# A change to a kernel

A Trainium2 kernel in Tile for eight cores. Each change is traced through the code before it is run; then its result is given, and at the end why.

## The inputs

From the reference program:

~~~python
kernel_name = 'mk_recurrent_d1_jaxref_r8_4da4af'
~~~

The reference program's inputs, by name, type and shape, before any split over the cores:

~~~text
L0_attn_x: bfloat16 [8, 512, 128]
L0_attn_Wkqv: bfloat16 [4, 128, 384]
L0_attn_Wm1: bfloat16 [4, 128, 256]
L0_attn_bm1: bfloat16 [4, 256]
L0_attn_Wm2: bfloat16 [4, 128, 128]
L0_attn_bm2: bfloat16 [4, 128]
L0_attn_gn_g: bfloat16 [4, 128]
L0_attn_gn_b: bfloat16 [4, 128]
L0_attn_Wf1: bfloat16 [4, 128, 256]
L0_attn_bf1: bfloat16 [4, 256]
L0_attn_Wf2: bfloat16 [4, 256, 128]
L0_attn_bf2: bfloat16 [4, 128]
L0_attn_ln_g: bfloat16 [4, 128]
L0_attn_ln_b: bfloat16 [4, 128]
L0_ffn_gate_w: bfloat16 [128, 8]
L0_ffn_w1: bfloat16 [8, 128, 512]
L0_ffn_b1: bfloat16 [8, 512]
L0_ffn_w2: bfloat16 [8, 512, 128]
L0_ffn_b2: bfloat16 [8, 128]
~~~

## The kernel

This version passes the check below.

~~~python
import numpy as np
import ml_dtypes
import concourse.bass as bass
import concourse.tile as tile
from concourse import mybir
from concourse.kernels.custom_comms.mesh import tile_mesh_allgather_device
from contextlib import ExitStack
BF = mybir.dt.bfloat16
FH = mybir.dt.float16
F32 = mybir.dt.float32
AF = mybir.ActivationFunctionType
OP = mybir.AluOpType
AX = mybir.AxisListType
L, S, D, NT, E = 4, 512, 128, 4, 8
ZS = 1.0 / 256.0
PS = 1.0 / 256.0
LATER = -20000
def input_shard_spec():
    return {"L0_attn_x": (("core_a", "core_b", "hbm"), None, None)}
def kernel(tc: tile.TileContext, ins: dict, outs: list) -> None:
    nc = tc.nc
    out = outs[0]
    V, A, P, T = nc.vector, nc.scalar, nc.gpsimd, nc.tensor
    eye = np.eye(128, dtype=np.float32)
    one = np.ones((128, 128), np.float32)
    cb_np = np.concatenate([eye, one, one / 65536.0, one / 128.0], 1).astype(ml_dtypes.bfloat16)
    epc = np.full((128, 1), np.sqrt(128 * 1e-5), np.float32)
    ch_np = np.concatenate([eye, np.triu(one) * ZS, eye - 1.0 / 128.0, np.ones((128, 256)), epc, np.zeros((128, 1))], 1).astype(np.float16)
    tok = np.arange(512, dtype=np.float32).reshape(4, 128).T
    rn_np = (1.0 + np.sqrt(tok)) * np.sqrt(128.0) * ZS
    desc_np = np.tile(np.arange(8, 0, -1, dtype=np.float32)[None, :], (128, 4))
    cf_np = np.concatenate([rn_np, np.full((128, 4), -0.5), np.full((128, 4), 1e-5), desc_np], 1).astype(np.float32)
    cb_d = nc.inline_tensor(cb_np, name="cb_d")
    ch_d = nc.inline_tensor(ch_np, name="ch_d")
    cf_d = nc.inline_tensor(cf_np, name="cf_d")
    EPSM = float(1e-5 * PS * PS)
    with ExitStack() as es:
        cp = es.enter_context(tc.sbuf_pool(name="const", bufs=1))
        wk = es.enter_context(tc.sbuf_pool(name="work", bufs=2))
        sm = es.enter_context(tc.sbuf_pool(name="small", bufs=4))
        dr = es.enter_context(tc.tile_pool(name="dr", bufs=1, space=bass.MemoryType.DRAM))
        ps = es.enter_context(tc.psum_pool(name="ps", bufs=6))
        pm = es.enter_context(tc.psum_pool(name="pm", bufs=2))
        def pst(shape, dt=F32, name="c"):
            return ps.tile(shape, dt, tag="c", name=name)
        def pmt(shape, dt=F32, name="m"):
            return pm.tile(shape, dt, tag="m", name=name)
        X = cp.tile([128, 4, 128], BF, name="X")
        nc.sync.dma_start(out=X[:], in_=ins["L0_attn_x"][0].rearrange("(t p) d -> p t d", p=128))
        cf = cp.tile([128, cf_np.shape[1]], F32, name="cf")
        nc.sync.dma_start(out=cf[:], in_=cf_d[:])
        ch = cp.tile([128, ch_np.shape[1]], FH, name="ch")
        nc.sync.dma_start(out=ch[:], in_=ch_d[:])
        cb = cp.tile([128, 512], BF, name="cb")
        nc.sync.dma_start(out=cb[:], in_=cb_d[:])
        wkqv = cp.tile([128, L, 384], BF, name="wkqv")
        nc.sync.dma_start(out=wkqv[:], in_=ins["L0_attn_Wkqv"].rearrange("l d f -> d l f"))
        wm1 = cp.tile([128, L, 256], BF, name="wm1")
        nc.sync.dma_start(out=wm1[:], in_=ins["L0_attn_Wm1"].rearrange("l d f -> d l f"))
        R = cp.tile([128, 128], BF, name="R")
        rows, r0 = {}, 0
        for nm in ["L0_attn_gn_g", "L0_attn_gn_b", "L0_attn_bf2", "L0_attn_ln_g", "L0_attn_ln_b", "L0_attn_bm2"]:
            P.dma_start(out=R[r0 : r0 + 4, :], in_=ins[nm][:, :])
            rows[nm] = r0
            r0 += 4
        NR = r0
        bm1r = cp.tile([1, L, 256], BF, name="bm1r")
        P.dma_start(out=bm1r[:], in_=ins["L0_attn_bm1"][:, :].unsqueeze(0))
        bm2r = cp.tile([1, L, 128], BF, name="bm2r")
        nc.sync.dma_start(out=bm2r[:], in_=ins["L0_attn_bm2"][:, :].unsqueeze(0))
        bf1r = cp.tile([1, L, 256], BF, name="bf1r")
        nc.sync.dma_start(out=bf1r[:], in_=ins["L0_attn_bf1"][:, :].unsqueeze(0))
        gw = cp.tile([128, 8], BF, name="gw")
        nc.sync.dma_start(out=gw[:], in_=ins["L0_ffn_gate_w"][:, :])
        wm2 = cp.tile([128, L, 128], BF, name="wm2")
        nc.sync.dma_start(out=wm2[:], in_=ins["L0_attn_Wm2"].rearrange("l d f -> d l f"))
        wf1 = cp.tile([128, L, 256], BF, name="wf1")
        nc.sync.dma_start(out=wf1[:], in_=ins["L0_attn_Wf1"].rearrange("l d f -> d l f"))
        wf2 = cp.tile([128, L, 2, 128], BF, name="wf2")
        nc.sync.dma_start(out=wf2[:], in_=ins["L0_attn_Wf2"].rearrange("l (h p) d -> p l h d", p=128))
        lgB = cp.tile([128, L, 128], BF, name="lgB")
        nc.sync.dma_start(out=lgB[:], in_=ins["L0_attn_ln_g"][:, :].partition_broadcast(128))
        lbB = cp.tile([128, L, 128], BF, name="lbB")
        nc.sync.dma_start(out=lbB[:], in_=ins["L0_attn_ln_b"][:, :].partition_broadcast(128))
        w1 = cp.tile([128, E, 128, 4], BF, name="w1")
        nc.sync.dma_start(out=w1[:].rearrange("p e f c -> p e (f c)"), in_=ins["L0_ffn_w1"].rearrange("e d f -> d e f"))
        w2 = cp.tile([128, E, 4, 128], BF, name="w2")
        nc.sync.dma_start(out=w2[:].rearrange("p e c d -> p e (c d)"), in_=ins["L0_ffn_w2"].rearrange("e (p c) d -> p e (c d)", p=128))
        b1r = cp.tile([8, 128, 4], BF, name="b1r")
        nc.sync.dma_start(out=b1r[:].rearrange("e f c -> e (f c)"), in_=ins["L0_ffn_b1"][:, :])
        b2r = cp.tile([8, 128], BF, name="b2r")
        nc.sync.dma_start(out=b2r[:], in_=ins["L0_ffn_b2"][:, :])
        identb, onesb, invN, inv128 = (cb[:, i * 128 : (i + 1) * 128] for i in range(4))
        ident, upper, cent = (ch[:, i * 128 : (i + 1) * 128] for i in range(3))
        ones1 = ch[0:1, 384:640]
        epsc = ch[0:1, 640:641]
        rn, nhalf, epst = cf[:, 0:4], cf[:, 4:8], cf[:, 8:12]
        desc = cf[:, 12:44].rearrange("p (t e) -> p t e", e=8)
        def rsqrt(dst, src, n):
            P.tensor_tensor(out=dst, in0=src, in1=nhalf[:, 0:n], op=OP.pow)
        mv0 = cp.tile([128, 4, 2], F32, name="mv0")
        for t in range(4):
            st = sm.tile([128, 6], F32, name="st0")
            V.bn_stats(out=st[:], in_=X[:, t, :])
            V.bn_aggr(out=mv0[:, t, :], in_=st[:])
        ve0 = sm.tile([128, 4], F32, name="ve0")
        V.tensor_tensor(out=ve0[:], in0=mv0[:, :, 1], in1=epst, op=OP.add)
        rstd0 = cp.tile([128, 4], F32, name="rstd0")
        rsqrt(rstd0[:], ve0[:], 4)
        def new_h():
            h = wk.tile([128, 4, 132], FH, name="htok")
            P.memset(h[:, :, 128:129], 1.0)
            return h
        htok = new_h()
        xnT = cp.tile([128, 512], FH, name="xnT")
        for hf in range(2):
            tp = pst([128, 2, 128], FH, "tp")
            for k in range(2):
                t = 2 * hf + k
                V.tensor_scalar(out=htok[:, t, 0:128], in0=X[:, t, :], scalar1=mv0[:, t, 0:1], scalar2=rstd0[:, t : t + 1], op0=OP.subtract, op1=OP.mult)
                T.transpose(tp[:, k, :], htok[:, t, 0:128], ident)
            A.activation(out=xnT[:, hf * 256 : hf * 256 + 256], in_=tp[:].rearrange("p t d -> p (t d)"), func=AF.Copy)
        pt_ps = pmt([128, 64], BF, "pt_ps")
        T.transpose(pt_ps[:, 0:NR], R[0:NR, :], identb[0:NR, 0:NR])
        PT = cp.tile([128, 32], F32, name="PT")
        V.tensor_copy(out=PT[:, 0:NR], in_=pt_ps[:, 0:NR])
        def par(nm, i):
            return PT[:, rows[nm] + i : rows[nm] + i + 1]
        AT, W1f, W2h, Wbar, Wf2c, bfr, gbb, b2c = [], [], [], [], [], [], [], []
        def prep_a(l):
            tpw = pmt([128, 3, 128], BF, "tpw")
            for i in range(3):
                T.transpose(tpw[:, i, :], wkqv[:, l, i * 128 : (i + 1) * 128], identb)
            wT = wk.tile([128, 3, 128], BF, name="wT")
            A.activation(out=wT[:], in_=tpw[:], func=AF.Copy)
            fold = pmt([128, 384], F32, "fold")
            T.matmul(fold[:, 0:128], lhsT=wT[:, 1, :], rhs=wT[:, 0, :], start=True, stop=True)
            T.matmul(fold[:, 128:384], lhsT=wT[:, 2, :], rhs=wm1[:, l, :], start=True, stop=True)
            fw = cp.tile([128, 384], FH, name=f"fw{l}")
            A.activation(out=fw[:], in_=fold[:], func=AF.Copy)
            AT.append(fw[:, 0:128])
            W1f.append(fw[:, 128:384])
        def prep_b(l):
            h2 = cp.tile([128, 128], BF, name=f"w2h{l}")
            ws = sm.tile([128, 1], F32, name="ws")
            V.tensor_scalar(out=h2[:], in0=wm2[:, l, :], scalar1=0.5, scalar2=0.0, op0=OP.mult, op1=OP.add, accum_out=ws[:])
            W2h.append(h2)
            wb = cp.tile([128, 128], BF, name=f"wb{l}")
            V.tensor_scalar(out=wb[:], in0=invN, scalar1=ws[:], scalar2=None, op0=OP.mult)
            Wbar.append(wb)
            rs = sm.tile([128, 2], F32, name="rs")
            V.tensor_reduce(out=rs[:], in_=wf2[:, l, :, :], axis=AX.X, op=OP.add)
            V.tensor_scalar(out=rs[:], in0=rs[:], scalar1=1.0 / 128, scalar2=None, op0=OP.mult)
            wc = cp.tile([128, 2, 128], FH, name=f"wf2c{l}")
            for h in range(2):
                V.tensor_scalar(out=wc[:, h, :], in0=wf2[:, l, h, :], scalar1=rs[:, h : h + 1], scalar2=None, op0=OP.subtract)
            Wf2c.append(wc)
            cc = cp.tile([128, 2], BF, name=f"b2c{l}")
            V.tensor_copy(out=cc[:, 0:1], in_=par("L0_attn_bf2", l))
            V.tensor_scalar(out=cc[:, 1:2], in0=par("L0_attn_bm2", l), scalar1=PS, scalar2=None, op0=OP.mult)
            b2c.append(cc)
            bp = pmt([1, 256], F32, "bp")
            T.matmul(bp[:], lhsT=cc[:, 0:1], rhs=wf1[:, l, :], start=True, stop=True)
            br = cp.tile([1, 256], FH, name=f"bfr{l}")
            V.tensor_tensor(out=br[:], in0=bf1r[:, l, :], in1=bp[:], op=OP.subtract)
            bfr.append(br)
            g = cp.tile([128, 1], F32, name=f"gbb{l}")
            V.tensor_tensor(out=g[:], in0=par("L0_attn_gn_b", l), in1=par("L0_attn_bf2", l), op=OP.add)
            gbb.append(g)
        b2s = cp.tile([1, L, 128], BF, name="b2s")
        V.tensor_scalar(out=b2s[:], in0=bm2r[:], scalar1=PS, scalar2=None, op0=OP.mult)
        prep_a(0)
        prep_b(0)
        fin = {}
        def evac(eng, dst, src):
            if eng is A:
                A.activation(out=dst, in_=src, func=AF.Copy)
            else:
                V.tensor_copy(out=dst, in_=src)
        def layer(l, hT, htok):
            last = l == L - 1
            HS = [slice(0, 256), slice(256, 512)]
            qT = wk.tile([128, 512], FH, name="qT")
            for hf in range(2):
                qp = pst([128, 256], F32, "qp")
                T.matmul(qp[:], lhsT=AT[l], rhs=hT[:, HS[hf]], start=True, stop=True)
                evac(A if hf == 0 else V, qT[:, HS[hf]], qp[:])
            Hp = pst([128, 3, 129], F32, "Hp")
            Hs = wk.tile([128, 3, 132], FH, name="Hs")
            for c in range(3):
                for t in range(c + 1):
                    T.matmul(Hp[:, c, :], lhsT=htok[:, t, 0:128], rhs=htok[:, t, 0:129], start=(t == 0), stop=(t == c))
            A.activation(out=Hs[:, :, 0:129], in_=Hp[:], func=AF.Copy, scale=ZS)
            hb = wk.tile([128, 512], FH, name="hb")
            for hf in range(2):
                V.tensor_scalar(out=hb[:, HS[hf]], in0=hT[:, HS[hf]], scalar1=gbb[l][:], scalar2=None, op0=OP.add)
            sT = wk.tile([128, 4, 128], FH, name="sT")
            for hf in range(2):
                sp = pst([128, 2, 128], F32, "sp")
                for k in range(2):
                    t = 2 * hf + k
                    sl = slice(t * 128, (t + 1) * 128)
                    T.matmul(sp[:, k, :], lhsT=hT[:, sl], rhs=qT[:, sl], start=True, stop=True)
                V.tensor_tensor(out=sT[:, 2 * hf : 2 * hf + 2, :], in0=sp[:], in1=upper.unsqueeze(1).to_broadcast([128, 2, 128]), op=OP.mult)
            zs = wk.tile([128, 4, 128], FH, name="zs")
            rT = wk.tile([128, 512], FH, name="rT")
            for hf in range(2):
                tq = pst([128, 2], F32, "tq")
                zp = pst([128, 2, 128], F32, "zp")
                for dst, c0, c1 in ((tq, 128, 129), (zp, 0, 128)):
                    for k in range(2):
                        t = 2 * hf + k
                        sl = slice(t * 128, (t + 1) * 128)
                        o = dst[:, k, :] if dst is zp else dst[:, k : k + 1]
                        if t:
                            T.matmul(o, lhsT=qT[:, sl], rhs=Hs[:, t - 1, c0:c1], start=True, stop=False)
                        T.matmul(o, lhsT=sT[:, t, :], rhs=htok[:, t, c0:c1], start=(t == 0), stop=True)
                c1_ = sm.tile([128, 2], F32, name="c1")
                V.tensor_tensor(out=c1_[:], in0=tq[:], in1=rn[:, 2 * hf : 2 * hf + 2], op=OP.max)
                cc = sm.tile([128, 2], F32, name="cc")
                V.scalar_tensor_tensor(out=cc[:], in0=tq[:], scalar=-1.0, in1=c1_[:], op0=OP.mult, op1=OP.max)
                rc = sm.tile([128, 2], F32, name="rc")
                V.reciprocal(out=rc[:], in_=cc[:])
                evac(A, zs[:, 2 * hf : 2 * hf + 2, :], zp[:])
                rp = pst([128, 2, 128], F32, "rp")
                for k in range(2):
                    t = 2 * hf + k
                    dg = wk.tile([128, 128], FH, name="dg", bufs=4)
                    V.tensor_scalar(out=dg[:], in0=ident, scalar1=rc[:, k : k + 1], scalar2=None, op0=OP.mult)
                    T.matmul(rp[:, k, :], lhsT=zs[:, t, :], rhs=dg[:], start=True, stop=True)
                evac(A if hf == 0 else V, rT[:, HS[hf]], rp[:].rearrange("p k i -> p (k i)"))
            pp = wk.tile([128, 512], FH, name="pp")
            pacc = sm.tile([128, 2], F32, name="pacc")
            pab = sm.tile([128, 2], BF, name="pab")
            ea = sm.tile([128, 2], F32, name="ea")
            eab = sm.tile([128, 2], BF, name="eab")
            mps = []
            mm = pst([128, 2], F32, "mm")
            for hf in range(2):
                ap_ = pst([128, 256], F32, "ap_")
                gp = pst([128, 256], F32, "gp")
                g2 = pst([128, 256], F32, "g2")
                for dst, h in ((ap_, 0), (gp, 1), (g2, 1)):
                    T.matmul(dst[:], lhsT=bm1r[:, l, h * 128 : h * 128 + 128], rhs=ones1, start=True, stop=False)
                for dst, h in ((ap_, 0), (gp, 1), (g2, 1)):
                    T.matmul(dst[:], lhsT=W1f[l][:, h * 128 : h * 128 + 128], rhs=rT[:, HS[hf]], start=False, stop=True)
                ab = wk.tile([128, 256], FH, name="ab")
                A.activation(out=ab[:], in_=ap_[:], func=AF.Copy, scale=PS)
                th = wk.tile([128, 256], FH, name="th")
                A.activation(out=th[:], in_=gp[:], func=AF.Tanh, scale=0.5)
                w = wk.tile([128, 256], FH, name="w")
                V.tensor_tensor(out=w[:], in0=g2[:], in1=ab[:], op=OP.mult)
                V.scalar_tensor_tensor(out=pp[:, HS[hf]], in0=th[:], scalar=1.0, in1=w[:], op0=OP.add, op1=OP.mult, accum_out=pacc[:, hf : hf + 1])
            for hf in range(2):
                mp = pst([128, 256], F32, "mp")
                T.matmul(mp[:], lhsT=b2s[:, l, :], rhs=ones1, start=True, stop=False)
                T.matmul(mp[:], lhsT=W2h[l][:], rhs=pp[:, HS[hf]], start=False, stop=True)
                mps.append(mp)
                sq = wk.tile([128, 256], BF, name="sq")
                A.activation(out=sq[:], in_=mp[:], func=AF.Square, accum_out=ea[:, hf : hf + 1])
            V.tensor_copy(out=pab[:], in_=pacc[:])
            T.matmul(mm[:, 0:1], lhsT=inv128, rhs=b2c[l][:, 1:2], start=True, stop=False)
            for hf in range(2):
                T.matmul(mm[:, 0:1], lhsT=Wbar[l][:], rhs=pab[:, hf : hf + 1], start=False, stop=(hf == 1))
            ms = sm.tile([128, 2], F32, name="ms")
            V.tensor_copy(out=ms[:, 0:1], in_=mm[:, 0:1])
            V.tensor_scalar(out=ms[:, 1:2], in0=ms[:, 0:1], scalar1=ms[:, 0:1], scalar2=EPSM, op0=OP.mult, op1=OP.subtract)
            V.tensor_copy(out=eab[:], in_=ea[:])
            m2 = pst([128, 1], F32, "m2")
            for hf in range(2):
                T.matmul(m2[:], lhsT=invN, rhs=eab[:, hf : hf + 1], start=(hf == 0), stop=(hf == 1))
            vv = sm.tile([128, 1], F32, name="vv")
            V.tensor_scalar(out=vv[:], in0=m2[:], scalar1=ms[:, 1:2], scalar2=None, op0=OP.subtract)
            rr = sm.tile([128, 1], F32, name="rr")
            rsqrt(rr[:], vv[:], 1)
            y = wk.tile([128, 512], FH, name="y")
            us = []
            for hf in range(2):
                u = wk.tile([128, 256], F32, name="u")
                V.tensor_scalar(out=u[:], in0=mps[hf][:], scalar1=ms[:, 0:1], scalar2=par("L0_attn_gn_g", l), op0=OP.subtract, op1=OP.mult)
                us.append(u)
            gl = [wk.tile([128, 512], FH, name=f"gl{h}") for h in range(2)]
            for hf in range(2):
                V.scalar_tensor_tensor(out=y[:, HS[hf]], in0=us[hf][:], scalar=rr[:], in1=hb[:, HS[hf]], op0=OP.mult, op1=OP.add)
            for hf in range(2):
                for h in range(2):
                    fp = pst([128, 256], F32, "fp")
                    T.matmul(fp[:], lhsT=bfr[l][:, h * 128 : (h + 1) * 128], rhs=ones1, start=True, stop=False)
                    T.matmul(fp[:], lhsT=wf1[:, l, h * 128 : (h + 1) * 128], rhs=y[:, HS[hf]], start=False, stop=True)
                    A.activation(out=gl[h][:, HS[hf]], in_=fp[:], func=AF.Gelu)
            nh = new_h() if not last else None
            hTn = wk.tile([128, 512], FH, name="hT") if not last else None
            dps = []
            for hf in range(2):
                dp = pst([128, 2, 129], F32, "dp")
                for k in range(2):
                    t = 2 * hf + k
                    sl = slice(t * 128, (t + 1) * 128)
                    if hf == 1:
                        T.matmul(dp[:, k, 128:129], lhsT=ones1[:, 0:128], rhs=epsc, start=True, stop=True)
                    T.matmul(dp[:, k, 0:128], lhsT=y[:, sl], rhs=cent, start=True, stop=False)
                    T.matmul(dp[:, k, 0:128], lhsT=gl[0][:, sl], rhs=Wf2c[l][:, 0, :], start=False, stop=False)
                    T.matmul(dp[:, k, 0:128], lhsT=gl[1][:, sl], rhs=Wf2c[l][:, 1, :], start=False, stop=True)
                dps.append(dp)
            for hf in range(2):
                dp = dps[hf]
                ve = sm.tile([128, 2], F32, name="ve")
                if hf == 0:
                    m4 = sm.tile([128, 2, 2], F32, name="m4")
                    for k in range(2):
                        s6 = sm.tile([128, 6], F32, name="s6")
                        V.bn_stats(out=s6[:], in_=dp[:, k, 0:128])
                        V.bn_aggr(out=m4[:, k, :], in_=s6[:])
                    V.tensor_scalar(out=ve[:], in0=m4[:, :, 1], scalar1=1e-5, scalar2=None, op0=OP.add)
                else:
                    for k in range(2):
                        sq = wk.tile([128, 129], BF, name="sq2")
                        A.activation(out=sq[:], in_=dp[:, k, :], func=AF.Square, scale=float(1.0 / np.sqrt(128.0)), accum_out=ve[:, k : k + 1])
                rs = sm.tile([128, 2], F32, name="rsd")
                rsqrt(rs[:], ve[:], 2)
                hs2 = slice(2 * hf, 2 * hf + 2)
                if not last:
                    xg = wk.tile([128, 2, 128], FH, name="xg")
                    V.tensor_tensor(out=xg[:], in0=dp[:, :, 0:128], in1=rs[:].unsqueeze(2).to_broadcast([128, 2, 128]), op=OP.mult)
                    tp = pst([128, 2, 128], FH, "tp")
                    for k in range(2):
                        T.transpose(tp[:, k, :], xg[:, k, :], ident)
                    tf = tp[:].rearrange("p t d -> p (t d)")
                    lg, lb = par("L0_attn_ln_g", l), par("L0_attn_ln_b", l)
                    if hf == 0:
                        A.activation(out=hTn[:, HS[hf]], in_=tf, func=AF.Identity, bias=lb, scale=lg)
                    else:
                        V.tensor_scalar(out=hTn[:, HS[hf]], in0=tf, scalar1=lg, scalar2=lb, op0=OP.mult, op1=OP.add)
                    xq = wk.tile([128, 2, 128], FH, name="xq")
                    V.tensor_tensor(out=xq[:], in0=xg[:], in1=lgB[:, l, :].unsqueeze(1).to_broadcast([128, 2, 128]), op=OP.mult)
                    P.tensor_tensor(out=nh[:, hs2, 0:128], in0=xq[:], in1=lbB[:, l, :].unsqueeze(1).to_broadcast([128, 2, 128]), op=OP.add)
                else:
                    xo = wk.tile([128, 2, 128], F32, name="xo")
                    for k in range(2):
                        V.scalar_tensor_tensor(out=xo[:, k, :], in0=dp[:, k, 0:128], scalar=rs[:, k : k + 1], in1=fin["G1"][:, 2 * hf + k, :], op0=OP.mult, op1=OP.mult)
                    V.tensor_tensor(out=fin["mine"][:, hs2, :], in0=xo[:], in1=fin["X1"][:, hs2, :], op=OP.add)
            return hTn, nh
        def moe():
            xp = pmt([128, 4, 128], BF, "xp")
            for t in range(4):
                T.transpose(xp[:, t, :], X[:, t, :], identb)
            xT = cp.tile([128, 512], BF, name="xT")
            A.activation(out=xT[:], in_=xp[:].rearrange("p t d -> p (t d)"), func=AF.Copy)
            lp = pmt([128, 5, 8], F32, "lp")
            for t in range(4):
                T.matmul(lp[:, t, :], lhsT=xT[:, t * 128 : (t + 1) * 128], rhs=gw[:], start=True, stop=True)
            T.matmul(lp[:, 4, :], lhsT=onesb, rhs=gw[:], start=True, stop=True)
            gsum = sm.tile([128, 8], F32, name="gsum")
            V.tensor_copy(out=gsum[:], in_=lp[:, 4, :])
            nm = sm.tile([128, 4], F32, name="nm")
            V.tensor_scalar(out=nm[:], in0=mv0[:, :, 0], scalar1=-1.0, scalar2=None, op0=OP.mult)
            lg = cp.tile([128, 4, 8], F32, name="lg")
            for t in range(4):
                V.scalar_tensor_tensor(out=lg[:, t, :], in0=gsum[:], scalar=nm[:, t : t + 1], in1=lp[:, t, :], op0=OP.mult, op1=OP.add)
            lm = sm.tile([128, 4], F32, name="lm")
            V.tensor_reduce(out=lm[:], in_=lg[:], axis=AX.X, op=OP.max)
            dd = cp.tile([128, 4, 8], F32, name="dd")
            V.tensor_tensor(out=dd[:], in0=lg[:], in1=lm[:].unsqueeze(2).to_broadcast([128, 4, 8]), op=OP.subtract)
            m8 = cp.tile([128, 4, 8], F32, name="m8")
            V.scalar_tensor_tensor(out=m8[:], in0=dd[:], scalar=0.0, in1=desc, op0=OP.is_ge, op1=OP.mult)
            fm = sm.tile([128, 4], F32, name="fm")
            V.tensor_reduce(out=fm[:], in_=m8[:], axis=AX.X, op=OP.max)
            sel = cp.tile([128, 4, 8], F32, name="sel")
            V.tensor_tensor(out=sel[:], in0=m8[:], in1=fm[:].unsqueeze(2).to_broadcast([128, 4, 8]), op=OP.is_equal)
            selb = cp.tile([128, 8, 4], BF, name="selb")
            V.tensor_copy(out=selb[:].rearrange("p e t -> p t e"), in_=sel[:])
            sp_ = pmt([32, 128], BF, "sp_")
            T.transpose(sp_[:], selb[:].rearrange("p e t -> p (e t)"), identb)
            sT32 = cp.tile([32, 128], BF, name="sT32")
            V.tensor_copy(out=sT32[:], in_=sp_[:])
            sd = dr.tile([8, 512], BF, name="sd")
            nc.sync.dma_start(out=sd[:, :].rearrange("e (t p) -> (e t) p", p=128), in_=sT32[:])
            selB = cp.tile([128, 8, 512], BF, name="selB")
            nc.sync.dma_start(out=selB[:], in_=sd[:, :].partition_broadcast(128))
            sel8 = cp.tile([8, 512], BF, name="sel8")
            nc.sync.dma_start(out=sel8[:], in_=sd[:, :])
            V.tensor_tensor(out=dd[:], in0=dd[:], in1=rstd0[:].unsqueeze(2).to_broadcast([128, 4, 8]), op=OP.mult)
            te = cp.tile([128, 4, 8], F32, name="te")
            A.activation(out=te[:], in_=dd[:], func=AF.Tanh, scale=0.5)
            dn = cp.tile([128, 4, 8], F32, name="dn")
            V.tensor_scalar(out=dn[:], in0=te[:], scalar1=-1.0, scalar2=1.0, op0=OP.mult, op1=OP.add)
            V.reciprocal(out=dn[:], in_=dn[:])
            V.scalar_tensor_tensor(out=dn[:], in0=te[:], scalar=1.0, in1=dn[:], op0=OP.add, op1=OP.mult)
            cw = cp.tile([128, 4], F32, name="cw")
            V.tensor_reduce(out=cw[:], in_=dn[:], axis=AX.X, op=OP.add)
            V.reciprocal(out=cw[:], in_=cw[:])
            hcw = cp.tile([128, 4], F32, name="hcw")
            V.tensor_scalar(out=hcw[:], in0=cw[:], scalar1=0.5, scalar2=None, op0=OP.mult)
            xm = cp.tile([128, 8, 512], FH, name="xm")
            for e in range(E):
                V.tensor_tensor(out=xm[:, e, :], in0=xnT[:], in1=selB[:, e, :], op=OP.mult)
            hm = cp.tile([128, 4, 512], FH, name="hm")
            for c in range(4):
                for hf in range(2):
                    hp = pmt([128, 256], F32, "hp")
                    sl = slice(hf * 256, hf * 256 + 256)
                    T.matmul(hp[:], lhsT=b1r[:, :, c], rhs=sel8[:, sl], start=True, stop=False)
                    for e in range(E):
                        T.matmul(hp[:], lhsT=w1[:, e, :, c], rhs=xm[:, e, sl], start=False, stop=(e == E - 1))
                    A.activation(out=hm[:, c, sl], in_=hp[:], func=AF.Gelu)
            yacc = cp.tile([128, 4, 128], F32, name="yacc")
            for e in range(E):
                for hf in range(2):
                    yp = pmt([128, 2, 128], F32, "yp")
                    ts = slice(2 * hf, 2 * hf + 2)
                    for k in range(2):
                        t = 2 * hf + k
                        for c in range(4):
                            T.matmul(yp[:, k, :], lhsT=hm[:, c, t * 128 : (t + 1) * 128], rhs=w2[:, e, c, :], start=(c == 0), stop=(c == 3))
                    if e == 0:
                        V.tensor_copy(out=yacc[:, ts, :], in_=yp[:])
                    else:
                        V.copy_predicated(yacc[:, ts, :], sel[:, ts, e].unsqueeze(2).to_broadcast([128, 2, 128]).bitcast(mybir.dt.uint32), yp[:])
            ff = cp.tile([128, 4, 128], F32, name="ff")
            gg = cp.tile([128, 4, 128], F32, name="gg")
            G1 = cp.tile([128, 4, 128], F32, name="G1")
            X1 = cp.tile([128, 4, 128], F32, name="X1")
            for t in range(4):
                bp2 = pmt([128, 128], F32, "bp2")
                T.matmul(bp2[:], lhsT=sel8[:, t * 128 : (t + 1) * 128], rhs=b2r[:], start=True, stop=True)
                V.tensor_tensor(out=ff[:, t, :], in0=yacc[:, t, :], in1=bp2[:], op=OP.add)
                tg = wk.tile([128, 128], F32, name="tg")
                A.activation(out=tg[:], in_=ff[:, t, :], func=AF.Tanh, scale=hcw[:, t : t + 1])
                V.tensor_scalar(out=ff[:, t, :], in0=ff[:, t, :], scalar1=hcw[:, t : t + 1], scalar2=None, op0=OP.mult)
                V.scalar_tensor_tensor(out=gg[:, t, :], in0=tg[:], scalar=1.0, in1=ff[:, t, :], op0=OP.add, op1=OP.mult)
                P.tensor_tensor(out=G1[:, t, :], in0=gg[:, t, :], in1=lgB[:, L - 1, :], op=OP.mult)
                P.tensor_tensor(out=X1[:, t, :], in0=gg[:, t, :], in1=lbB[:, L - 1, :], op=OP.mult)
                P.tensor_tensor(out=X1[:, t, :], in0=X1[:, t, :], in1=X[:, t, :], op=OP.add)
            fin.update(G1=G1, X1=X1)
        fin["mine"] = cp.tile([128, 4, 128], BF, name="mine")
        hT, htok = layer(0, xnT, htok)
        with tc.high_priority(offset=LATER):
            for l in range(1, L):
                prep_a(l)
                prep_b(l)
            moe()
        for l in range(1, L):
            hT, htok = layer(l, hT, htok)
        mine = fin["mine"]
        every = cp.tile([128, 8, 512], BF, name="every")
        tile_mesh_allgather_device(tc, every[:], mine[:].rearrange("p t d -> p (t d)"), "R p f -> S p R f", replica_groups=[list(range(8))])
        nc.sync.dma_start(out=out[:, :, :].rearrange("r (t p) d -> p r t d", p=128), in_=every[:].rearrange("p r (t d) -> p r t d", d=128))
~~~

## The check

Each version is built for the chip and then run in the instruction-level simulator with its race detector on. The run must end, and the outputs must be finite and agree with the reference within bounds. A version can fail by a data race, a semaphore race, a deadlock, NaN or inf, wrong values, a read of memory that it has not written, or a refusal by the build. The simulator fills memory that was never written with NaN and refuses most reads of bytes that still belong to an earlier tile. Tile gives a tile its slot at its first write; tiles of one tag take their slots in the order in which the code first writes them, while other ready work may be reordered; a deadlock over slots is found when the kernel is built. The race detector takes semaphore waits and drains, with what follows from them, as order. Queue order serves between TensorE's matmuls and transposes, except in the row-tile case below; on another engine it does not order a compute instruction's write after an earlier compute instruction's read, whatever the distance. It also counts as data races, when nothing orders them, two engines on one PSUM bank and 32-partition quadrant, reads included; two matmuls from different row tiles of one tiling mode into one bank and quadrant; and two Pool instructions in which different Q7 cores both read or both write the same 16 partitions, the cores being counted from each operand's start partition. A wait on an engine's compute instruction covers its earlier compute instructions. Most reads of SBUF or PSUM bytes last written under another tensor's name are refused, padding included.

## Change 1, to the kernel above

~~~diff
--- before.py
+++ after.py
@@ -3,7 +3,6 @@
 import concourse.bass as bass
 import concourse.tile as tile
 from concourse import mybir
-from concourse.kernels.custom_comms.mesh import tile_mesh_allgather_device
 from contextlib import ExitStack
 BF = mybir.dt.bfloat16
 FH = mybir.dt.float16
@@ -23,16 +22,20 @@
     V, A, P, T = nc.vector, nc.scalar, nc.gpsimd, nc.tensor
     eye = np.eye(128, dtype=np.float32)
     one = np.ones((128, 128), np.float32)
-    cb_np = np.concatenate([eye, one, one / 65536.0, one / 128.0], 1).astype(ml_dtypes.bfloat16)
-    epc = np.full((128, 1), np.sqrt(128 * 1e-5), np.float32)
-    ch_np = np.concatenate([eye, np.triu(one) * ZS, eye - 1.0 / 128.0, np.ones((128, 256)), epc, np.zeros((128, 1))], 1).astype(np.float16)
     tok = np.arange(512, dtype=np.float32).reshape(4, 128).T
     rn_np = (1.0 + np.sqrt(tok)) * np.sqrt(128.0) * ZS
     desc_np = np.tile(np.arange(8, 0, -1, dtype=np.float32)[None, :], (128, 4))
     cf_np = np.concatenate([rn_np, np.full((128, 4), -0.5), np.full((128, 4), 1e-5), desc_np], 1).astype(np.float32)
-    cb_d = nc.inline_tensor(cb_np, name="cb_d")
-    ch_d = nc.inline_tensor(ch_np, name="ch_d")
-    cf_d = nc.inline_tensor(cf_np, name="cf_d")
+    blob = np.concatenate(
+        [
+            eye.astype(ml_dtypes.bfloat16).view(np.uint16),
+            eye.astype(np.float16).view(np.uint16),
+            (np.triu(one) * ZS).astype(np.float16).view(np.uint16),
+            np.ascontiguousarray(cf_np).view(np.uint16),
+        ],
+        1,
+    )
+    c_d = nc.inline_tensor(np.ascontiguousarray(blob).view(np.float32), name="c_d")
     EPSM = float(1e-5 * PS * PS)
     with ExitStack() as es:
         cp = es.enter_context(tc.sbuf_pool(name="const", bufs=1))
@@ -46,32 +49,26 @@
         def pmt(shape, dt=F32, name="m"):
             return pm.tile(shape, dt, tag="m", name=name)
         X = cp.tile([128, 4, 128], BF, name="X")
-        nc.sync.dma_start(out=X[:], in_=ins["L0_attn_x"][0].rearrange("(t p) d -> p t d", p=128))
-        cf = cp.tile([128, cf_np.shape[1]], F32, name="cf")
-        nc.sync.dma_start(out=cf[:], in_=cf_d[:])
-        ch = cp.tile([128, ch_np.shape[1]], FH, name="ch")
-        nc.sync.dma_start(out=ch[:], in_=ch_d[:])
-        cb = cp.tile([128, 512], BF, name="cb")
-        nc.sync.dma_start(out=cb[:], in_=cb_d[:])
-        wkqv = cp.tile([128, L, 384], BF, name="wkqv")
-        nc.sync.dma_start(out=wkqv[:], in_=ins["L0_attn_Wkqv"].rearrange("l d f -> d l f"))
-        wm1 = cp.tile([128, L, 256], BF, name="wm1")
-        nc.sync.dma_start(out=wm1[:], in_=ins["L0_attn_Wm1"].rearrange("l d f -> d l f"))
-        R = cp.tile([128, 128], BF, name="R")
-        rows, r0 = {}, 0
-        for nm in ["L0_attn_gn_g", "L0_attn_gn_b", "L0_attn_bf2", "L0_attn_ln_g", "L0_attn_ln_b", "L0_attn_bm2"]:
-            P.dma_start(out=R[r0 : r0 + 4, :], in_=ins[nm][:, :])
-            rows[nm] = r0
-            r0 += 4
-        NR = r0
+        x_d = ins["L0_attn_x"][0]
+        nc.sync.dma_start(out=X[:], in_=x_d.rearrange("(t p) d -> p t d", p=128))
+        cst = cp.tile([128, blob.shape[1] // 2], F32, name="cst")
+        nc.sync.dma_start(out=cst[:], in_=c_d[:])
+        wkqv = [cp.tile([128, n, 384], BF, name=f"wkqv{n}") for n in (1, L - 1)]
+        wm1 = [cp.tile([128, n, 256], BF, name=f"wm1{n}") for n in (1, L - 1)]
+        wkqv_d = ins["L0_attn_Wkqv"].rearrange("l d f -> d l f")
+        wm1_d = ins["L0_attn_Wm1"].rearrange("l d f -> d l f")
+        nc.sync.dma_start(out=wkqv[0][:], in_=wkqv_d[:, 0:1, :])
+        nc.sync.dma_start(out=wm1[0][:], in_=wm1_d[:, 0:1, :])
+        gw = cp.tile([128, 8], BF, name="gw")
+        nc.sync.dma_start(out=gw[:], in_=ins["L0_ffn_gate_w"][:, :])
+        XP = cp.tile([128, 4, 128], BF, name="XP")
+        nc.sync.dma_start(out=XP[:], in_=x_d.rearrange("(p k) d -> p k d", k=4))
         bm1r = cp.tile([1, L, 256], BF, name="bm1r")
-        P.dma_start(out=bm1r[:], in_=ins["L0_attn_bm1"][:, :].unsqueeze(0))
+        nc.sync.dma_start(out=bm1r[:], in_=ins["L0_attn_bm1"][:, :].unsqueeze(0))
         bm2r = cp.tile([1, L, 128], BF, name="bm2r")
         nc.sync.dma_start(out=bm2r[:], in_=ins["L0_attn_bm2"][:, :].unsqueeze(0))
         bf1r = cp.tile([1, L, 256], BF, name="bf1r")
         nc.sync.dma_start(out=bf1r[:], in_=ins["L0_attn_bf1"][:, :].unsqueeze(0))
-        gw = cp.tile([128, 8], BF, name="gw")
-        nc.sync.dma_start(out=gw[:], in_=ins["L0_ffn_gate_w"][:, :])
         wm2 = cp.tile([128, L, 128], BF, name="wm2")
         nc.sync.dma_start(out=wm2[:], in_=ins["L0_attn_Wm2"].rearrange("l d f -> d l f"))
         wf1 = cp.tile([128, L, 256], BF, name="wf1")
@@ -82,31 +79,39 @@
         nc.sync.dma_start(out=lgB[:], in_=ins["L0_attn_ln_g"][:, :].partition_broadcast(128))
         lbB = cp.tile([128, L, 128], BF, name="lbB")
         nc.sync.dma_start(out=lbB[:], in_=ins["L0_attn_ln_b"][:, :].partition_broadcast(128))
-        w1 = cp.tile([128, E, 128, 4], BF, name="w1")
-        nc.sync.dma_start(out=w1[:].rearrange("p e f c -> p e (f c)"), in_=ins["L0_ffn_w1"].rearrange("e d f -> d e f"))
-        w2 = cp.tile([128, E, 4, 128], BF, name="w2")
-        nc.sync.dma_start(out=w2[:].rearrange("p e c d -> p e (c d)"), in_=ins["L0_ffn_w2"].rearrange("e (p c) d -> p e (c d)", p=128))
-        b1r = cp.tile([8, 128, 4], BF, name="b1r")
-        nc.sync.dma_start(out=b1r[:].rearrange("e f c -> e (f c)"), in_=ins["L0_ffn_b1"][:, :])
-        b2r = cp.tile([8, 128], BF, name="b2r")
-        nc.sync.dma_start(out=b2r[:], in_=ins["L0_ffn_b2"][:, :])
-        identb, onesb, invN, inv128 = (cb[:, i * 128 : (i + 1) * 128] for i in range(4))
-        ident, upper, cent = (ch[:, i * 128 : (i + 1) * 128] for i in range(3))
-        ones1 = ch[0:1, 384:640]
-        epsc = ch[0:1, 640:641]
+        nc.sync.dma_start(out=wkqv[1][:], in_=wkqv_d[:, 1:L, :])
+        nc.sync.dma_start(out=wm1[1][:], in_=wm1_d[:, 1:L, :])
+        R = cp.tile([128, 128], BF, name="R")
+        identb = cst[:, 0:64].bitcast(BF)
+        ident, upper = cst[:, 64:128].bitcast(FH), cst[:, 128:192].bitcast(FH)
+        cf = cst[:, 192:236]
         rn, nhalf, epst = cf[:, 0:4], cf[:, 4:8], cf[:, 8:12]
         desc = cf[:, 12:44].rearrange("p (t e) -> p t e", e=8)
+        onesb = cp.tile([128, 128], BF, name="onesb")
+        invN = cp.tile([128, 128], BF, name="invN")
+        inv128 = cp.tile([128, 128], BF, name="inv128")
+        cent = cp.tile([128, 128], FH, name="cent")
+        ones1_t = cp.tile([1, 256], FH, name="ones1")
+        epsc_t = cp.tile([1, 1], FH, name="epsc")
+        ones1, epsc = ones1_t[:], epsc_t[:]
+        P.memset(ones1, 1.0)
+        P.memset(epsc, float(np.sqrt(128 * 1e-5)))
+        P.memset(onesb[:], 1.0)
+        P.memset(invN[:], 1.0 / 65536.0)
+        P.memset(inv128[:], 1.0 / 128.0)
         def rsqrt(dst, src, n):
             P.tensor_tensor(out=dst, in0=src, in1=nhalf[:, 0:n], op=OP.pow)
-        mv0 = cp.tile([128, 4, 2], F32, name="mv0")
-        for t in range(4):
-            st = sm.tile([128, 6], F32, name="st0")
-            V.bn_stats(out=st[:], in_=X[:, t, :])
-            V.bn_aggr(out=mv0[:, t, :], in_=st[:])
-        ve0 = sm.tile([128, 4], F32, name="ve0")
-        V.tensor_tensor(out=ve0[:], in0=mv0[:, :, 1], in1=epst, op=OP.add)
-        rstd0 = cp.tile([128, 4], F32, name="rstd0")
-        rsqrt(rstd0[:], ve0[:], 4)
+        def stats(x, name, ts):
+            m = cp.tile([128, len(ts), 2], F32, name=f"mv{name}")
+            for k, t in enumerate(ts):
+                st = sm.tile([128, 6], F32, name="st0")
+                V.bn_stats(out=st[:], in_=x[:, t, :])
+                V.bn_aggr(out=m[:, k, :], in_=st[:])
+            v = sm.tile([128, 4], F32, name="ve0")[:, 0 : len(ts)]
+            V.tensor_tensor(out=v, in0=m[:, :, 1], in1=epst[:, 0 : len(ts)], op=OP.add)
+            r = cp.tile([128, len(ts)], F32, name=f"rstd{name}")
+            rsqrt(r[:], v, len(ts))
+            return m, r
         def new_h():
             h = wk.tile([128, 4, 132], FH, name="htok")
             P.memset(h[:, :, 128:129], 1.0)
@@ -114,28 +119,44 @@
         htok = new_h()
         xnT = cp.tile([128, 512], FH, name="xnT")
         for hf in range(2):
+            mv0, rstd0 = stats(X, f"a{hf}", (2 * hf, 2 * hf + 1))
             tp = pst([128, 2, 128], FH, "tp")
             for k in range(2):
                 t = 2 * hf + k
-                V.tensor_scalar(out=htok[:, t, 0:128], in0=X[:, t, :], scalar1=mv0[:, t, 0:1], scalar2=rstd0[:, t : t + 1], op0=OP.subtract, op1=OP.mult)
+                V.tensor_scalar(out=htok[:, t, 0:128], in0=X[:, t, :], scalar1=mv0[:, k, 0:1], scalar2=rstd0[:, k : k + 1], op0=OP.subtract, op1=OP.mult)
                 T.transpose(tp[:, k, :], htok[:, t, 0:128], ident)
             A.activation(out=xnT[:, hf * 256 : hf * 256 + 256], in_=tp[:].rearrange("p t d -> p (t d)"), func=AF.Copy)
-        pt_ps = pmt([128, 64], BF, "pt_ps")
-        T.transpose(pt_ps[:, 0:NR], R[0:NR, :], identb[0:NR, 0:NR])
+        rows, NR = {}, 0
+        for nm in ["L0_attn_gn_g", "L0_attn_gn_b", "L0_attn_bf2", "L0_attn_ln_g", "L0_attn_ln_b", "L0_attn_bm2"]:
+            tc.keep_in_program_order(P.dma_start(out=R[NR : NR + 4, :], in_=ins[nm][:, :]))
+            rows[nm] = NR
+            NR += 4
+        w1 = cp.tile([128, E, 128, 4], BF, name="w1")
+        P.dma_start(out=w1[:].rearrange("p e f c -> p e (f c)"), in_=ins["L0_ffn_w1"].rearrange("e d f -> d e f"))
+        w2 = cp.tile([128, E, 4, 128], BF, name="w2")
+        P.dma_start(out=w2[:].rearrange("p e c d -> p e (c d)"), in_=ins["L0_ffn_w2"].rearrange("e (p c) d -> p e (c d)", p=128))
+        b1r = cp.tile([8, 128, 4], BF, name="b1r")
+        P.dma_start(out=b1r[:].rearrange("e f c -> e (f c)"), in_=ins["L0_ffn_b1"][:, :])
+        b2r = cp.tile([8, 128], BF, name="b2r")
+        P.dma_start(out=b2r[:], in_=ins["L0_ffn_b2"][:, :])
         PT = cp.tile([128, 32], F32, name="PT")
-        V.tensor_copy(out=PT[:, 0:NR], in_=pt_ps[:, 0:NR])
+        def params():
+            pt_ps = pmt([128, 64], BF, "pt_ps")
+            T.transpose(pt_ps[:, 0:NR], R[0:NR, :], identb[0:NR, 0:NR])
+            tc.keep_in_program_order(V.tensor_copy(out=PT[:, 0:NR], in_=pt_ps[:, 0:NR]))
+            V.tensor_scalar(out=cent[:], in0=ident, scalar1=-1.0 / 128.0, scalar2=None, op0=OP.add)
         def par(nm, i):
             return PT[:, rows[nm] + i : rows[nm] + i + 1]
         AT, W1f, W2h, Wbar, Wf2c, bfr, gbb, b2c = [], [], [], [], [], [], [], []
         def prep_a(l):
             tpw = pmt([128, 3, 128], BF, "tpw")
             for i in range(3):
-                T.transpose(tpw[:, i, :], wkqv[:, l, i * 128 : (i + 1) * 128], identb)
+                T.transpose(tpw[:, i, :], wkqv[l > 0][:, max(l - 1, 0), i * 128 : (i + 1) * 128], identb)
             wT = wk.tile([128, 3, 128], BF, name="wT")
             A.activation(out=wT[:], in_=tpw[:], func=AF.Copy)
             fold = pmt([128, 384], F32, "fold")
             T.matmul(fold[:, 0:128], lhsT=wT[:, 1, :], rhs=wT[:, 0, :], start=True, stop=True)
-            T.matmul(fold[:, 128:384], lhsT=wT[:, 2, :], rhs=wm1[:, l, :], start=True, stop=True)
+            T.matmul(fold[:, 128:384], lhsT=wT[:, 2, :], rhs=wm1[l > 0][:, max(l - 1, 0), :], start=True, stop=True)
             fw = cp.tile([128, 384], FH, name=f"fw{l}")
             A.activation(out=fw[:], in_=fold[:], func=AF.Copy)
             AT.append(fw[:, 0:128])
@@ -143,10 +164,10 @@
         def prep_b(l):
             h2 = cp.tile([128, 128], BF, name=f"w2h{l}")
             ws = sm.tile([128, 1], F32, name="ws")
-            V.tensor_scalar(out=h2[:], in0=wm2[:, l, :], scalar1=0.5, scalar2=0.0, op0=OP.mult, op1=OP.add, accum_out=ws[:])
+            tc.keep_in_program_order(V.tensor_scalar(out=h2[:], in0=wm2[:, l, :], scalar1=0.5, scalar2=0.0, op0=OP.mult, op1=OP.add, accum_out=ws[:]))
             W2h.append(h2)
             wb = cp.tile([128, 128], BF, name=f"wb{l}")
-            V.tensor_scalar(out=wb[:], in0=invN, scalar1=ws[:], scalar2=None, op0=OP.mult)
+            V.tensor_scalar(out=wb[:], in0=invN[:], scalar1=ws[:], scalar2=None, op0=OP.mult)
             Wbar.append(wb)
             rs = sm.tile([128, 2], F32, name="rs")
             V.tensor_reduce(out=rs[:], in_=wf2[:, l, :, :], axis=AX.X, op=OP.add)
@@ -168,9 +189,7 @@
             V.tensor_tensor(out=g[:], in0=par("L0_attn_gn_b", l), in1=par("L0_attn_bf2", l), op=OP.add)
             gbb.append(g)
         b2s = cp.tile([1, L, 128], BF, name="b2s")
-        V.tensor_scalar(out=b2s[:], in0=bm2r[:], scalar1=PS, scalar2=None, op0=OP.mult)
         prep_a(0)
-        prep_b(0)
         fin = {}
         def evac(eng, dst, src):
             if eng is A:
@@ -191,9 +210,6 @@
                 for t in range(c + 1):
                     T.matmul(Hp[:, c, :], lhsT=htok[:, t, 0:128], rhs=htok[:, t, 0:129], start=(t == 0), stop=(t == c))
             A.activation(out=Hs[:, :, 0:129], in_=Hp[:], func=AF.Copy, scale=ZS)
-            hb = wk.tile([128, 512], FH, name="hb")
-            for hf in range(2):
-                V.tensor_scalar(out=hb[:, HS[hf]], in0=hT[:, HS[hf]], scalar1=gbb[l][:], scalar2=None, op0=OP.add)
             sT = wk.tile([128, 4, 128], FH, name="sT")
             for hf in range(2):
                 sp = pst([128, 2, 128], F32, "sp")
@@ -229,6 +245,13 @@
                     V.tensor_scalar(out=dg[:], in0=ident, scalar1=rc[:, k : k + 1], scalar2=None, op0=OP.mult)
                     T.matmul(rp[:, k, :], lhsT=zs[:, t, :], rhs=dg[:], start=True, stop=True)
                 evac(A if hf == 0 else V, rT[:, HS[hf]], rp[:].rearrange("p k i -> p (k i)"))
+            if l == 0:
+                params()
+                prep_b(0)
+                tc.keep_in_program_order(V.tensor_scalar(out=b2s[:], in0=bm2r[:], scalar1=PS, scalar2=None, op0=OP.mult))
+            hb = wk.tile([128, 512], FH, name="hb")
+            for hf in range(2):
+                V.tensor_scalar(out=hb[:, HS[hf]], in0=hT[:, HS[hf]], scalar1=gbb[l][:], scalar2=None, op0=OP.add)
             pp = wk.tile([128, 512], FH, name="pp")
             pacc = sm.tile([128, 2], F32, name="pacc")
             pab = sm.tile([128, 2], BF, name="pab")
@@ -259,7 +282,7 @@
                 sq = wk.tile([128, 256], BF, name="sq")
                 A.activation(out=sq[:], in_=mp[:], func=AF.Square, accum_out=ea[:, hf : hf + 1])
             V.tensor_copy(out=pab[:], in_=pacc[:])
-            T.matmul(mm[:, 0:1], lhsT=inv128, rhs=b2c[l][:, 1:2], start=True, stop=False)
+            T.matmul(mm[:, 0:1], lhsT=inv128[:], rhs=b2c[l][:, 1:2], start=True, stop=False)
             for hf in range(2):
                 T.matmul(mm[:, 0:1], lhsT=Wbar[l][:], rhs=pab[:, hf : hf + 1], start=False, stop=(hf == 1))
             ms = sm.tile([128, 2], F32, name="ms")
@@ -268,7 +291,7 @@
             V.tensor_copy(out=eab[:], in_=ea[:])
             m2 = pst([128, 1], F32, "m2")
             for hf in range(2):
-                T.matmul(m2[:], lhsT=invN, rhs=eab[:, hf : hf + 1], start=(hf == 0), stop=(hf == 1))
+                T.matmul(m2[:], lhsT=invN[:], rhs=eab[:, hf : hf + 1], start=(hf == 0), stop=(hf == 1))
             vv = sm.tile([128, 1], F32, name="vv")
             V.tensor_scalar(out=vv[:], in0=m2[:], scalar1=ms[:, 1:2], scalar2=None, op0=OP.subtract)
             rr = sm.tile([128, 1], F32, name="rr")
@@ -295,10 +318,10 @@
                 dp = pst([128, 2, 129], F32, "dp")
                 for k in range(2):
                     t = 2 * hf + k
-                    sl = slice(t * 128, (t + 1) * 128)
+                    sl = slice(t, 512, 4) if last else slice(t * 128, (t + 1) * 128)
                     if hf == 1:
                         T.matmul(dp[:, k, 128:129], lhsT=ones1[:, 0:128], rhs=epsc, start=True, stop=True)
-                    T.matmul(dp[:, k, 0:128], lhsT=y[:, sl], rhs=cent, start=True, stop=False)
+                    T.matmul(dp[:, k, 0:128], lhsT=y[:, sl], rhs=cent[:], start=True, stop=False)
                     T.matmul(dp[:, k, 0:128], lhsT=gl[0][:, sl], rhs=Wf2c[l][:, 0, :], start=False, stop=False)
                     T.matmul(dp[:, k, 0:128], lhsT=gl[1][:, sl], rhs=Wf2c[l][:, 1, :], start=False, stop=True)
                 dps.append(dp)
@@ -338,22 +361,23 @@
                     xo = wk.tile([128, 2, 128], F32, name="xo")
                     for k in range(2):
                         V.scalar_tensor_tensor(out=xo[:, k, :], in0=dp[:, k, 0:128], scalar=rs[:, k : k + 1], in1=fin["G1"][:, 2 * hf + k, :], op0=OP.mult, op1=OP.mult)
-                    V.tensor_tensor(out=fin["mine"][:, hs2, :], in0=xo[:], in1=fin["X1"][:, hs2, :], op=OP.add)
+                    V.tensor_tensor(out=fin["mine"][hf][:], in0=xo[:], in1=fin["X1"][:, hs2, :], op=OP.add)
             return hTn, nh
-        def moe():
+        def route():
             xp = pmt([128, 4, 128], BF, "xp")
             for t in range(4):
-                T.transpose(xp[:, t, :], X[:, t, :], identb)
+                T.transpose(xp[:, t, :], XP[:, t, :], identb)
             xT = cp.tile([128, 512], BF, name="xT")
             A.activation(out=xT[:], in_=xp[:].rearrange("p t d -> p (t d)"), func=AF.Copy)
             lp = pmt([128, 5, 8], F32, "lp")
             for t in range(4):
                 T.matmul(lp[:, t, :], lhsT=xT[:, t * 128 : (t + 1) * 128], rhs=gw[:], start=True, stop=True)
-            T.matmul(lp[:, 4, :], lhsT=onesb, rhs=gw[:], start=True, stop=True)
+            T.matmul(lp[:, 4, :], lhsT=onesb[:], rhs=gw[:], start=True, stop=True)
+            mvp, rstdp = stats(XP, "p", (0, 1, 2, 3))
             gsum = sm.tile([128, 8], F32, name="gsum")
             V.tensor_copy(out=gsum[:], in_=lp[:, 4, :])
             nm = sm.tile([128, 4], F32, name="nm")
-            V.tensor_scalar(out=nm[:], in0=mv0[:, :, 0], scalar1=-1.0, scalar2=None, op0=OP.mult)
+            V.tensor_scalar(out=nm[:], in0=mvp[:, :, 0], scalar1=-1.0, scalar2=None, op0=OP.mult)
             lg = cp.tile([128, 4, 8], F32, name="lg")
             for t in range(4):
                 V.scalar_tensor_tensor(out=lg[:, t, :], in0=gsum[:], scalar=nm[:, t : t + 1], in1=lp[:, t, :], op0=OP.mult, op1=OP.add)
@@ -379,7 +403,7 @@
             nc.sync.dma_start(out=selB[:], in_=sd[:, :].partition_broadcast(128))
             sel8 = cp.tile([8, 512], BF, name="sel8")
             nc.sync.dma_start(out=sel8[:], in_=sd[:, :])
-            V.tensor_tensor(out=dd[:], in0=dd[:], in1=rstd0[:].unsqueeze(2).to_broadcast([128, 4, 8]), op=OP.mult)
+            V.tensor_tensor(out=dd[:], in0=dd[:], in1=rstdp[:].unsqueeze(2).to_broadcast([128, 4, 8]), op=OP.mult)
             te = cp.tile([128, 4, 8], F32, name="te")
             A.activation(out=te[:], in_=dd[:], func=AF.Tanh, scale=0.5)
             dn = cp.tile([128, 4, 8], F32, name="dn")
@@ -391,9 +415,17 @@
             V.reciprocal(out=cw[:], in_=cw[:])
             hcw = cp.tile([128, 4], F32, name="hcw")
             V.tensor_scalar(out=hcw[:], in0=cw[:], scalar1=0.5, scalar2=None, op0=OP.mult)
+            fin.update(sel=sel, selB=selB, sel8=sel8, hcw=hcw)
+        def moe():
+            sel, selB, sel8, hcw = (fin[k] for k in ("sel", "selB", "sel8", "hcw"))
             xm = cp.tile([128, 8, 512], FH, name="xm")
             for e in range(E):
-                V.tensor_tensor(out=xm[:, e, :], in0=xnT[:], in1=selB[:, e, :], op=OP.mult)
+                V.tensor_tensor(
+                    out=xm[:, e, :].rearrange("d (k p) -> d k p", k=4),
+                    in0=xnT[:].rearrange("d (p k) -> d k p", k=4),
+                    in1=selB[:, e, :].rearrange("d (k p) -> d k p", k=4),
+                    op=OP.mult,
+                )
             hm = cp.tile([128, 4, 512], FH, name="hm")
             for c in range(4):
                 for hf in range(2):
@@ -430,9 +462,11 @@
                 V.scalar_tensor_tensor(out=gg[:, t, :], in0=tg[:], scalar=1.0, in1=ff[:, t, :], op0=OP.add, op1=OP.mult)
                 P.tensor_tensor(out=G1[:, t, :], in0=gg[:, t, :], in1=lgB[:, L - 1, :], op=OP.mult)
                 P.tensor_tensor(out=X1[:, t, :], in0=gg[:, t, :], in1=lbB[:, L - 1, :], op=OP.mult)
-                P.tensor_tensor(out=X1[:, t, :], in0=X1[:, t, :], in1=X[:, t, :], op=OP.add)
+                P.tensor_tensor(out=X1[:, t, :], in0=X1[:, t, :], in1=XP[:, t, :], op=OP.add)
             fin.update(G1=G1, X1=X1)
-        fin["mine"] = cp.tile([128, 4, 128], BF, name="mine")
+        fin["mine"] = [cp.tile([128, 2, 128], BF, name=f"mine{i}") for i in range(2)]
+        with tc.high_priority(offset=-150):
+            route()
         hT, htok = layer(0, xnT, htok)
         with tc.high_priority(offset=LATER):
             for l in range(1, L):
@@ -442,6 +476,14 @@
         for l in range(1, L):
             hT, htok = layer(l, hT, htok)
         mine = fin["mine"]
-        every = cp.tile([128, 8, 512], BF, name="every")
-        tile_mesh_allgather_device(tc, every[:], mine[:].rearrange("p t d -> p (t d)"), "R p f -> S p R f", replica_groups=[list(range(8))])
-        nc.sync.dma_start(out=out[:, :, :].rearrange("r (t p) d -> p r t d", p=128), in_=every[:].rearrange("p r (t d) -> p r t d", d=128))
+        every = [cp.tile([128, 8, 256], BF, name=f"every{i}") for i in range(2)]
+        with tc.collective(replica_groups=[list(range(8))], shared_outs=[every[0][:], every[1][:]], sems=2) as cc:
+            for i in range(2):
+                cc.remote_dma_broadcast_einops(every[i][:], mine[i][:].rearrange("p t d -> p (t d)"), remote_sem=cc.sems[i], repeat="R p f -> S p R f")
+            for i in range(2):
+                cc.wait_inc(cc.sems[i], 16, acquire=[every[i][:]])
+        for i in range(2):
+            nc.sync.dma_start(
+                out=out[:, :, :].rearrange("r (p k) d -> p r k d", k=4)[:, :, 2 * i : 2 * i + 2, :],
+                in_=every[i][:].rearrange("p r (k d) -> p r k d", d=128),
+            )
~~~

### Trace

1. Hunks in order.
- The mesh allgather import goes.
- Three inline constants become one `blob`, viewed as fp32.
- Loads: `cst` replaces `cf`, `ch` and `cb`; `wkqv` and `wm1` split into layer 0 and layers 1-3; a second input copy `XP` is added; `R`, `w1`, `w2`, `b1r` and `b2r` load later, from Pool.
- `onesb`, `invN`, `inv128`, `ones1` and `epsc` become Pool memsets; `cent` is computed on VectorE.
- `stats` is called per half of X and once for XP.
- `params()`, `prep_b(0)`, `b2s` and `hb` move into the layer, after `rT`.
- The last layer uses `slice(t, 512, 4)`; `mine` splits in two.
- `route()` is cut out of `moe()` and placed before layer 0 with offset -150; `xm` gets rearranged views.
- The gather becomes `tc.collective` with two semaphores; the output store uses `(p k)`.

2. Blob widths. Per row in uint16: 128 + 128 + 128 + 88 (cf has 4+4+4+32 = 44 fp32) = 472, so 236 fp32 columns. `cst` is `[128, 472 // 2]` = 236. The slices 0:64, 64:128, 128:192 and 192:236 tile it exactly. Could the packed pairs form an fp32 NaN? The halves are 0x3f80, 0x3c00, 0x1c00 or 0, so no word has an all-ones exponent. The DMA has equal dtypes and does not cast. `bitcast(BF)` on 64 fp32 gives 128 columns at aligned offsets, still under the name `cst`. How the builder treats a width-changing bitcast is not printed.

3. Memset constants. `invN` = 2^-16 and `inv128` = 2^-7 are exact in bf16. `epsc` is the same sqrt(0.00128), rounded to fp16. Every old `invN` or `inv128` use now has `[:]`. The memsets write SBUF from partition 0, which is legal for Pool. `cent` is ident + (-1/128): 0.9921875 on the diagonal and -0.0078125 elsewhere, exact in fp16. It is written in `params()` during layer 0, and its first reader is the `dp` matmul later in that layer. Tile tracks that dependence.

4. `stats`. For `a0`, ts = (0,1): `m` is [128,2,2] and both k are written; `v` is two columns of the `ve0` tile, and only those are read. For `a1`, k = 0,1 means t = 2,3, and the normalise uses `mv0[:, k, 0:1]` with `X[:, t, :]`. For `p` there are four. Tag `st0` has 4 slots for 8 uses; each is released by its own `bn_aggr`. The `mva0`, `mva1` and `mvp` tags are distinct, so no bufs=1 tile is recycled. Closed.

5. Split weights. l = 0 reads index 0 of the first tile; l = 1 reads index 0 of the second; l = 3 reads index 2 of `[128, 3, 384]`. The sources are `0:1` and `1:L`. The mapping is right.

6. Moved preparation: does anything in layer 0 read a list before it is filled? `AT[0]` and `W1f[0]` come from `prep_a(0)`, still before the layer. `gbb[0]` is first read by `hb`, now below `prep_b(0)`. `W2h`, `Wbar`, `b2c`, `bfr`, `Wf2c` and `b2s` are read later still. `PT` is written by `params()` before `prep_b(0)` uses `par`. R rows 0-23 get six 4-row DMAs, NR = 24, and only `R[0:NR, :]` is transposed, so no unwritten row is read. No early reader remains.

7. Slots of tag `m` (2 banks). First writes go: `tpw`, `fold`, then `xp`, `lp`, `sp_` in `route`, then `pt_ps`, `bp` in layer 0, then the later layers' folds and `moe`. Could `pt_ps` wait on something that waits on layer 0? It needs `lp` released, whose readers are the `gsum` and `lg` ops. These need XP, gw, `onesb` and `mvp`, none from layer 0. `sp_` frees after `sT32`, likewise independent. With the VectorE copy in `params()` pinned by `keep_in_program_order`, and the tiles of tag `m` taking their slots in the order in which the code first writes them, the order demanded agrees with the order of the code, and each tile is released before its successor's needs. No cycle. The method's body is not printed.

8. Tag `c` (6 banks). In the last layer `dp` for hf = 0 now reads columns 0 to 508, so both halves of `y` and `gl`. All four `fp` tiles come before either `dp`, and each `fp` is freed by its Gelu. Both `mp` tiles were freed by `u`. The two `dp` tiles then have room; nothing waits on `dp`'s successors.

9. Permutation. XP puts token 4p+k on partition p, slot k. `route` transposes slot t into columns t*128+p, so `lg`, `sel` and `hcw` hold token 4p+t at [p, t]. `selb` transposed gives row e*4+t, and `sd[e, t*128+p]` is that token. `xm` output `(k p)` at column k*128+p takes `xnT` column 4p+k and the `selB` column k*128+p: the same token. `hm` for t = 2 uses columns 256-383, giving tokens 4p+2, matching `sel[:, ts, e]`, `sel8` and XP in X1. In the last layer `slice(3, 512, 4)` is 3..511, 128 columns, so `dp` partition p holds token 4p+3, matching `G1[:, 3, :]`. A strided stationary operand steps only along the free dimension. Earlier layers keep consecutive blocks, which the causal mask needs. Values agree.

10. Output. `mine[hf]` holds slots 2hf and 2hf+1. `every[i]` row r is 256 elements; the store view `(k d)` with k = 2 goes to `out` slots 2i:2i+2 of `(p k)`. For i = 1, p = 5, k = 0 this is row 22 = 4*5+2. Right.

11. Collective. Two separate semaphores carry the halves, so one half's increments cannot satisfy the other's wait. Is 16 the full count? Eight senders each reach every core; 16 SDMA engines divided over 8 destinations would give 2 increments per sender, 8*2 = 16. The Trainium skill's DMA page says that only the full count means all data landed; it does not give the division for a broadcast, so the count is plausible rather than proved. Both `every` tiles are in `shared_outs`, used nowhere earlier, and named in `acquire` before the store reads them. No transposing DMA exists to clash with the remote writes.

12. Pool. New Pool operands all start at partition 0, so the core mapping agrees between neighbours. Pool touches no PSUM. The w1 and w2 DMAs keep dtype and shape and only change issuer.

13. Weighing. No fault follows from the printed lines. The riskiest new access is the store's read of `every[i]`, closed by `cc.wait_inc(cc.sems[i], 16, acquire=[every[i][:]])` if 16 is the full count, with the width-changing bitcast second. The forecast is a pass.

Verdict before the run: it passes the check (chance of passing: 80 in 100).

### Result

The version passed the check.

## Why change 1 passed

A near version produced NaN or inf:

~~~text
concourse.bass_interp.WorkerFailure: Worker process crashed during simulation: 1 (exit code 1), 2 (exit code 1), 5 (exit code 1), 6 (exit code 1), 7 (exit code 1)
Worker 1 raised bass_rust.NonfiniteError: c_d has 11 nan elements, 0.01820709745762712%
(The other workers' errors are in this exception's `raised`, and on stderr.)
~~~

From that version to this one:

~~~diff
--- before.py
+++ after.py
@@ -36,5 +36,5 @@
         1,
     )
-    c_d = nc.inline_tensor(np.ascontiguousarray(blob).view(np.float16), name="c_d")
+    c_d = nc.inline_tensor(np.ascontiguousarray(blob).view(np.float32), name="c_d")
     EPSM = float(1e-5 * PS * PS)
     with ExitStack() as es:
@@ -52,5 +52,5 @@
         x_d = ins["L0_attn_x"][0]
         nc.sync.dma_start(out=X[:], in_=x_d.rearrange("(t p) d -> p t d", p=128))
-        cst = cp.tile([128, blob.shape[1]], FH, name="cst")
+        cst = cp.tile([128, blob.shape[1] // 2], F32, name="cst")
         nc.sync.dma_start(out=cst[:], in_=c_d[:])
         wkqv = [cp.tile([128, n, 384], BF, name=f"wkqv{n}") for n in (1, L - 1)]
@@ -83,7 +83,7 @@
         nc.sync.dma_start(out=wm1[1][:], in_=wm1_d[:, 1:L, :])
         R = cp.tile([128, 128], BF, name="R")
-        identb = cst[:, 0:128].bitcast(BF)
-        ident, upper = cst[:, 128:256], cst[:, 256:384]
-        cf = cst[:, 384 : 384 + 88].bitcast(F32)
+        identb = cst[:, 0:64].bitcast(BF)
+        ident, upper = cst[:, 64:128].bitcast(FH), cst[:, 128:192].bitcast(FH)
+        cf = cst[:, 192:236]
         rn, nhalf, epst = cf[:, 0:4], cf[:, 4:8], cf[:, 8:12]
         desc = cf[:, 12:44].rearrange("p (t e) -> p t e", e=8)
~~~

The packed constant `blob` could most easily have broken through the dtype it is viewed as. Its 472 uint16 columns hold bf16, fp16 and fp32 bit patterns, and the simulator tests what a DMA reads for finiteness in the dtype of the view it reads through; the load reads `c_d[:]` with no bitcast, so here that is the dtype of `c_d`.

The near version used `.view(np.float16)`. That cut each fp32 word of `cf_np` into two fp16 values, and a low half is arbitrary mantissa bits: a five-bit exponent field of all ones reads as inf or NaN. The message counts 11 NaN elements at 0.018207%, and 11 of 128 * 472 = 60416 is that share. By elimination the sources are low halves of `rn_np`, whose square roots fill the mantissa. The other fp32 entries are safe: -0.5 and the integers in `desc_np` have zero low halves, and 1e-5 has 0xc5ac, finite in fp16. The high halves of all the fp32 entries, and the 16-bit sections, are finite in fp16 too.

This version uses `.view(np.float32)`. The `cf` words are then their own finite values. The 16-bit sections pair halves from 0x3f80, 0x3c00, 0x1c00 and 0, and no such word has an all-ones fp32 exponent. The slices 0:64, 64:128, 128:192 and 192:236 then recover each part, the first three by `bitcast`.

The refusal of `c_d` comes from the message; the bit patterns come from the code.

On a chip. No chip run of this version is shown, and a pass in the simulator leaves that open.

The trace in hindsight. The forecast was right. Step 2 decided it: it asked whether a packed word could be an fp32 NaN and closed that with the right halves.

Step 8 is false where it says "`dp` for hf = 0 now reads columns 0 to 508": k = 1 gives t = 1, whose slice ends at 509, so the range is 0 to 509. The slot argument is unaffected. Step 1 is loose where it lists `hb` among what moves into the layer: `hb` was already there and only moves down, below `rT`.

Step 11 guessed the count of 16 from a division of engines. The value holds, because each of 8 senders adds 2 to every receiver's semaphore, and the reads of the `acquire` buffers wait for it. Steps 2 and 7 rested on unprinted behaviour of `bitcast` and `keep_in_program_order`. The pass settles that the build accepts both here and finds no slot deadlock.

To carry over. When constants of several dtypes are packed into one inline tensor, check every element that an instruction or a DMA reads for NaN or inf in the dtype of the view it is read through, which is the declared dtype only where the read takes no bitcast: fp32 words viewed as fp16 expose arbitrary mantissa halves, while these fp16 and bf16 pairs viewed as fp32 stay finite.
